# A change to a kernel

A Trainium2 kernel in raw Bass. Each change is traced through the code before it is run; then its result is given, and at the end why.

## The inputs

From the reference program:

~~~python
kernel_name = 'mk_gnn_resnorm_d2_gnn_r8_ac1039'
_drawn_inputs = setup_inputs
def setup_inputs(seed: int=0):
    np.random.seed(seed)
    _w = jnp.asarray
    def _rec_inputs():
        import jax
        import jax.numpy as jnp
        _gk = jax.random.key(seed)
        x = -0.0009044 + 1 * jax.random.normal(jax.random.fold_in(_gk, 1), (12500, 32), jnp.float32)
        src = jax.random.randint(jax.random.fold_in(_gk, 2), (400000,), 0, 12500, jnp.int32)
        dst = jax.random.randint(jax.random.fold_in(_gk, 3), (400000,), 0, 12500, jnp.int32)
        _o = jnp.argsort(dst, stable=True)
        src = src[_o]
        dst = dst[_o]
        edge_attr_32 = -9.77346e-05 + 0.999888 * jax.random.normal(jax.random.fold_in(_gk, 12), (400000, 32), jnp.float32)
        return (x, src, dst, edge_attr_32)
    x, src, dst, edge_attr_32 = _rec_inputs()
    def _L0_gnn_setup():
        import jax, jax.numpy as jnp
        import numpy as np
        N_NODES = 6250
        N_EDGES = 200000
        D_FEAT = 32
        key = jax.random.key(seed)
        k1, k2, k3, k4 = jax.random.split(key, 4)
        node_feat = jax.random.normal(k1, (N_NODES, D_FEAT), dtype=jnp.float32)
        edge_feat = jax.random.normal(k2, (N_EDGES, D_FEAT), dtype=jnp.float32)
        eps = jnp.zeros((1,), dtype=jnp.float32)
        src = jax.random.randint(k3, (N_EDGES,), 0, N_NODES, dtype=jnp.int64)
        dst = jax.random.randint(k4, (N_EDGES,), 0, N_NODES, dtype=jnp.int64)
        return {'node_feat': node_feat, 'edge_feat': edge_feat, 'eps': eps, 'src': src, 'dst': dst}
    _L0_gnn_all = _L0_gnn_setup()
    _L0_gnn_in = {k: v for k, v in _L0_gnn_all.items() if k in ('eps',)}
    del _L0_gnn_all
    def _L1_gnn_setup():
        import jax, jax.numpy as jnp
        import numpy as np
        N_NODES = 12500
        key = jax.random.key(seed)
        k1, k2, k3 = jax.random.split(key, 3)
        node_f = jax.random.normal(k1, (N_NODES, 32), dtype=jnp.float32)
        src = jax.random.randint(k2, (200000,), 0, N_NODES, dtype=jnp.int64)
        dst = jax.random.randint(k3, (200000,), 0, N_NODES, dtype=jnp.int64)
        return {'node_f': node_f, 'src': src, 'dst': dst}
    _L1_gnn_all = _L1_gnn_setup()
    _L1_gnn_in = {k: v for k, v in _L1_gnn_all.items() if k in ()}
    del _L1_gnn_all
    return {'x': x, 'src': src, 'dst': dst, 'edge_attr_32': edge_attr_32, 'L0_gnn_eps': _L0_gnn_in['eps']}
def setup_inputs(seed=0):
    import zlib
    import numpy as np
    out = dict(_drawn_inputs(seed))
    spreads = {}
    factors = {}
    for name, (base, spread) in spreads.items():
        noise = np.random.default_rng([zlib.crc32(name.encode()), seed]).standard_normal(out[name].shape)
        drawn = base * np.exp(spread * noise) if base else spread * noise
        out[name] = jnp.asarray(drawn.astype(out[name].dtype))
    for name, factor in factors.items():
        out[name] = (out[name] * factor).astype(out[name].dtype)
    return out
~~~

## The kernel

This version passes the check below. Parts that the changes do not touch are left out, as marked.

~~~python
import concourse.bass as bass
from concourse import mybir
from contextlib import ExitStack
F32, BF16, F16, I32, U32 = mybir.dt.float32, mybir.dt.bfloat16, mybir.dt.float16, mybir.dt.int32, mybir.dt.uint32
ALU = mybir.AluOpType
ACT = mybir.ActivationFunctionType
AX = mybir.AxisListType
P = 128
PARTS = 3
SPAN = 7
LN_EPS = 1e-5
ROUND = 12582912.0
def build(nc, x, src, dst, edge, eps, out, table, x1):
    N, D = x.shape
    E = src.shape[0]
    J = 25
    GE = P * J
    G = E // GE
    W = P
    C = -(-N // P)
    DE = D + 1
    D3 = PARTS * D
    TAIL = N - (P - 1) * C
    JG = 8
    JA = 16
    BANDS = [(0, P - 16), (P - 16, P - 1)]
    NC = 93
    CE0 = E - NC * GE
    NG = CE0 // (JG * P)
    KEYS = C * SPAN
    HK = KEYS // 2
    CH = 5
    CC, CS = C // 2, CH * SPAN
    HB = J // CH - 1
    BT, LT = HB * CH, CH
    HT = [13, J - 13]
    HS = [n * SPAN for n in HT]
# ... lines 38 to 41 left out
    with ExitStack() as ctx:
        def allocators(stack):
            return (lambda name, shape, dt=F32: stack.enter_context(nc.sbuf_tensor(name, shape, dt)),
                    lambda name: stack.enter_context(nc.psum_tensor(name, [P, 512], F32)))
        sb, pb = allocators(ctx)
        def sem(name):
            return ctx.enter_context(nc.semaphore(name))
# ... lines 49 to 54 left out
        ident = sb("ident", [P, P])
        fold = sb("fold", [D3, D])
# ... lines 57 to 64 left out
        eps_t = sb("eps_t", [P, 1])
        ln_eps = sb("ln_eps", [P, 1])
        acc = sb("acc", [D3, P * C + W])
        r_out = sb("r_out", [P, C])
        r_in = sb("r_in", [P, C])
        x_parts = sb("x_parts", [P, C, D3], BF16)
# ... lines 71 to 80 left out
        s_x = sem("s_x")
        s_prep = sem("s_prep")
        s_in = [sem(f"s_in{k}") for k in range(2)]
        s_mark = sem("s_mark")
# ... lines 85 to 91 stand in the diff
                self.s, self.n = s, 0
            def __call__(self, ins):
# ... lines 94 to 100 stand in the diff
            return ap.unsqueeze(1).to_broadcast([P, n, P])
        def load_indices(sp, g, n, src_d, dst_d, base_d, s):
            e0, ne = g * (n * P), n * P
            sp.dma_start(src_d, src[bass.ds(e0, ne)].rearrange("(p j) -> p j", p=P)).then_inc(s, 16)
# ... lines 105 to 107 left out
        def load_edges(sp, g, edge_d, s):
            e0 = g * GE
            sp.dma_start(edge_d.rearrange("p j d -> p (j d)"),
                         edge[bass.ds(e0, GE), :].rearrange("(p j) d -> p (j d)", p=P)).then_inc(s, 16)
        def gathers(gp, j0, j1, nodes, rows_d, src_d, s):
            for j in range(j0, j1):
                gp.indirect_dma_start(
# ... lines 115 to 122 stand in the diff
            def _(gp):
                gp.iota(iota_i[:, :], [[1, P]], base=0, channel_multiplier=0).then_inc(s_const, 1)
                gp.iota(col_i[:, :], [[0, 1]], base=0, channel_multiplier=1).then_inc(s_const, 1)
                gp.iota(keys_i, [[1, KEYS]], base=0, channel_multiplier=0).then_inc(s_const, 1)
            @block.vector
# ... lines 128 to 133 stand in the diff
                V(ve.tensor_copy(key_iota, keys_i))
                V(ve.tensor_copy(iota[:, :], iota_i[:, :]))
                V(ve.tensor_copy(iota_ps, iota_i[:, :]))
                V(ve.tensor_copy(col[:, :], col_i[:, :]))
# ... lines 138 to 173 left out
                src_t = sb("src_t", [P, 2, J], I32)
                dst_t = sb("dst_t", [P, 2, J], I32)
                base_t = sb("base_t", [P, 2, 1], I32)
                edge_t = sb("edge_t", [P, 2, J, D])
                rows = sb("rows", [P, 2, J, D])
                msg = sb("msg", [P, J, DE])
                rel = sb("rel", [P, J])
# ... lines 181 to 183 left out
                dst_hot = sb("dst_hot", [P, J, W])
# ... lines 185 to 198 left out
                first = sb("first", [J, NC])
# ... lines 200 to 212 left out
                z_rows = [[sem(f"z_rows{k}{piece}") for piece in "ab"] for k in range(2)]
# ... lines 214 to 389 left out
                    def _(gp):
                        for h in range(2):
                            gp.iota(pick_i[:, h, :], [[1, max(HT)], [0, SPAN]], base=h * HT[0], channel_multiplier=0).then_inc(s_const, 1)
                        def step(g, slot, use, building):
                            if starts(g):
                                gp.wait_ge(s_in[slot], (use + 1) * 64)
                                gp.sem_inc(s_mark, 1)
                                for piece, (j0, j1) in enumerate(HALVES):
                                    gathers(gp, j0, j1, x[:, :], rows[:, slot, :, :], src_t[:, slot, :], z_rows[slot][piece])
                        turns(gp, step)
# ... lines 400 to 434 left out
                            def sums(j0, j1):
                                for j in range(j0, j1):
                                    last = te.matmul(agg[:, :], msg[:, j, :], dst_hot[:, j, :], start=(j == 0), stop=(j == J - 1))
                                return last
# ... lines 439 to 484 left out
        def layer_1():
# ... lines 486 to 495 left out
            def within(k, lo, hi):
                return not isinstance(k, int) or lo <= k <= hi
            def up_to(k, most):
                return min(k, most) if isinstance(k, int) else k
            with ExitStack() as own:
                sb, pb = allocators(own)
                src_t = sb("src_1", [P, 2, JG], I32)
                dst_t = sb("dst_1", [P, 2, JG], I32)
                rows = sb("rows_1", [P, 2, JG, D3], BF16)
                rel = sb("rel_1", [P, JG])
                dst_hot = sb("dst_hot_1", [P, JG, W], BF16)
                hi_g = sb("hi_g1", [P, 2, LT])
                key_g = sb("key_g1", [P, 2, LT])
                hi_hot = sb("hi_hot_1", [P, 2, LT, P], BF16)
                key_hot = sb("key_hot_1", [P, 2, LT, KEYS], BF16)
# ... lines 511 to 521 stand in the diff
                l_rows = [sem(f"l_rows{k}") for k in range(2)]
                l_load = [[sem(f"l_load{k}{h}") for h in range(2)] for k in range(2)]
# ... lines 524 to 526 left out
                l_chunk = sem("l_chunk")
                l_place = sem("l_place")
# ... lines 529 to 534 stand in the diff
                l_put = sem("l_put")
                l_counts = sem("l_counts")
                l_prod = sem("l_prod")
                with nc.Block() as block:
                    @block.sync
                    def _(sp):
                        def step(k, slot, use):
                            for h in range(2):
                                if within(k, 2, NC - 1):
                                    sp.wait_ge(l_half, k * 2 + (h - 3))
                                sp.dma_start(counts[:, slot, h, 0:HB, :, :].rearrange("p q c d -> p (q c d)"),
                                             stash[h][bass.ds(k, 1), :, :].squeeze(0)).then_inc(l_load[slot][h], 16)
                        each(sp, step, NC - 1)
                    @block.gpsimd
                    def _(gp):
                        def step(k, slot, use):
                            gp.wait_ge(l_src, k + 1)
                            gp.sem_inc(s_mark, 1)
                            if within(k, 2, NG):
                                gp.wait_ge(l_sum, k - 1)
                                gp.sem_inc(s_mark, 1)
                            gathers(gp, 0, JG, table[:, :], rows[:, slot, :, :], src_t[:, slot, :], l_rows[slot])
                        each(gp, step, NG - 1)
                    @block.vector
                    def _(ve):
                        ve.sem_inc(l_moved, 1)
                        def step(k, slot, use):
# ... lines 562 to 571 left out
                            if building:
# ... lines 573 to 575 left out
                                if within(k, 2, NC - 1):
                                    ve.wait_ge(l_built, k * LT - LT)
                                ve.tensor_tensor(hi_hot[:, slot, :, :], tiles_of(iota_ps, LT), last_dim(hi_g[:, slot, :], P), ALU.is_equal)
                                for t in range(LT):
                                    last = ve.tensor_scalar(key_hot[:, slot, t, :], key_iota, key_g[:, slot, t:t + 1], None, ALU.is_equal)
# ... lines 581 to 591 stand in the diff
                                ve.tensor_tensor(dst_hot[:, :, :], tiles_of(iota_ps, JG), last_dim(rel_all[:, bass.ds(k, 1), :].squeeze(1), W),
                                                 ALU.is_equal).then_inc(l_hot, 1)
                            if placing:
# ... lines 595 to 597 left out
                                for h in range(2):
                                    last = ve.tensor_copy(slots[0:HS[h], h, :], slot_ps[0:HS[h], h * D:(h + 1) * D])
                                last.then_inc(l_place, 1)
                                first = ve.value_load(first_i[0:1, bass.ds(k - 2, 1)], min_val=0, max_val=N - 1)
                                ve.wait_ge(l_put, k - 1)
# ... lines 603 to 612 stand in the diff
                                    sc.wait_ge(l_slot, k - 1)
                                sc.activation(prod[:, :], applied[:, :], ACT.Copy).then_inc(l_prod, 1)
                            if within(k + 1, 0, NC - 1):
                                built_counts(sc, k + 1, 1 - slot)
                        def built_counts(sc, k, slot):
                            for t in range(LT):
                                sc.wait_ge(l_built, k * LT + (t + 1))
                                sc.activation(counts[:, slot, :, HB, :, t * SPAN:(t + 1) * SPAN],
                                              built[(slot * LT + t) % 2][:, :, 0:HK].rearrange("p h (c d) -> p h c d", d=SPAN), ACT.Copy).then_inc(l_counts, 1)
                        built_counts(sc, 0, 0)
                        each(sc, step, LAST)
                    @block.tensor
                    def _(te):
                        def step(k, slot, use):
                            other = 1 - slot
                            gathered = within(k, 1, NG)
                            building = within(k, 0, NC - 1)
                            applying = within(k, 1, NC)
                            placing = within(k, 2, NC + 1)
                            def build(t):
# ... lines 633 to 642 left out
                            def sum_rows():
# ... lines 644 to 647 left out
                                if within(k, 2, NG):
                                    te.wait_ge(l_added, k - 1)
# ... lines 650 to 655 stand in the diff
                                if c0 == 0:
                                    te.wait_ge(l_counts, up_to(k, NC) * LT)
                                    if within(k, 2, NC):
# ... lines 659 to 675 left out
                            def put_slots():
# ... lines 677 to 679 left out
                                for h in range(2):
                                    last = te.matmul(put, slots[0:HS[h], h, :], place_hot[0:HS[h], h, :], start=(h == 0), stop=(h == 1))
# ... lines 682 to 687 stand in the diff
                            apply(CC // 2, CC)
                            build(2)
                            apply(CC, CC + CC // 2)
                            build(3)
                            put_slots()
# ... lines 693 to 699 stand in the diff
            src_t, dst_t, rows, rel, dst_hot, agg = buffers
            v0 = V.n
            g_in, g_rows, g_v, g_a, g_pe = (sem(f"g_{what}{layer}") for what in ("in", "rows", "v", "a", "pe"))
# ... lines 703 to 705 left out
            with nc.Block() as block:
# ... lines 707 to 713 left out
                def _(sp):
                    with when_lost(sp):
                        with sp.Fori(0, groups) as g:
                            sp.wait_ge(g_v, g * VT + 1)
                            load_indices(sp, g, n, src_t[:, 0, 0:n], dst_t[:, 0, 0:n], None, g_in)
                            if layer == 0:
                                load_edges(sp, g, edge_t[:, 0, :, :], g_in)
                @block.gpsimd
                def _(gp):
                    with when_lost(gp):
                        with gp.Fori(0, groups) as g:
                            gp.wait_ge(g_in, (g + 1) * IN)
                            gp.sem_inc(s_mark, 1)
                            gathers(gp, 0, n, nodes, rows[:, 0, :, :], src_t[:, 0, :], g_rows)
# ... lines 728 to 734 stand in the diff
                            ve.tensor_copy(rel[:, 0:n], dst_t[:, 0, 0:n]).then_inc(g_v, 1)
                            if layer == 0:
                                ve.wait_ge(g_rows, (g + 1) * (16 * n))
                                ve.tensor_tensor(edge_t[:, 0, :, :], edge_t[:, 0, :, :], rows[:, 0, :, :], ALU.add).then_inc(g_v, 1)
# ... lines 739 to 749 left out
                    def _(sc):
                        with when_lost(sc):
                            with sc.Fori(0, groups) as g:
                                sc.wait_ge(g_v, g * VT + 3)
                                sc.activation(msg[:, :, 0:D], edge_t[:, 0, :, :], ACT.Relu).then_inc(g_a, 1)
                @block.tensor
                def _(te):
                    with when_lost(te):
                        with te.Fori(0, groups) as g:
                            if layer == 0:
                                te.wait_ge(g_a, g + 1)
                            else:
                                te.wait_ge(g_rows, (g + 1) * (16 * n))
                            te.sem_inc(s_mark, 1)
# ... lines 764 to 918 stand in the diff
    import concourse.bacc as _bacc
# ... lines 920 to 923 left out
    for name in _INS:
        a = _np.ascontiguousarray(inputs[name])
        arrays[f"in_{name}"] = a
        args.append(nc.dram_tensor(f"in_{name}", a.shape, _mybir.dt.from_np(a.dtype), kind="ExternalInput").ap())
# ... lines 928 to 930 left out
    table = nc.dram_tensor("table", (padded, PARTS * d), _mybir.dt.bfloat16, kind="Internal").ap()
    x1 = nc.dram_tensor("x1", (padded, d), _mybir.dt.float32, kind="Internal").ap()
# ... lines 933 to 935 left out
~~~

## The check

Each version is built for the chip and then run in the instruction-level simulator with its race detector on. The run must end, and the outputs must be finite and agree with the reference within bounds. A version can fail by a data race, a semaphore race, a deadlock, NaN or inf, wrong values, a read of memory that it has not written, or a refusal by the build. The simulator fills memory that was never written with NaN and refuses most reads of bytes that still belong to an earlier tile. The race detector takes semaphore waits and drains, with what follows from them, as order. Queue order serves between TensorE's matmuls and transposes, except in the row-tile case below; on another engine it does not order a compute instruction's write after an earlier compute instruction's read, whatever the distance. It also counts as data races, when nothing orders them, two engines on one PSUM bank and 32-partition quadrant, reads included; two matmuls from different row tiles of one tiling mode into one bank and quadrant; and two Pool instructions in which different Q7 cores both read or both write the same 16 partitions, the cores being counted from each operand's start partition. A wait on an engine's compute instruction covers its earlier compute instructions. Most reads of SBUF or PSUM bytes last written under another tensor's name are refused, padding included.

## Change 1, to the kernel above

~~~diff
--- before.py
+++ after.py
@@ -85,7 +85,6 @@
         s_v = sem("s_v")
         s_a = sem("s_a")
         s_pe = sem("s_pe")
-        s_gp = sem("s_gp")
         s_out = sem("s_out")
         class Tally:
             def __init__(self, s):
@@ -94,7 +93,7 @@
                 ins.then_inc(self.s, 1)
                 self.n += 1
                 return self.n
-        V, A, PE, GP = Tally(s_v), Tally(s_a), Tally(s_pe), Tally(s_gp)
+        V, A, PE = Tally(s_v), Tally(s_a), Tally(s_pe)
         def last_dim(ap, n):
             return ap.unsqueeze(2).to_broadcast([ap.shape[0], ap.shape[1], n])
         def tiles_of(ap, n):
@@ -115,8 +114,9 @@
                     rows_d[:, j, :], None, nodes,
                     bass.IndirectOffsetOnAxis(ap=src_d[:, j:j + 1].bitcast(U32), axis=0),
                 ).then_inc(s, 16)
-        first_layer = ctx.enter_context(ExitStack())
-        x_0 = first_layer.enter_context(nc.sbuf_tensor("x_0", [P, C, D], F32))
+        x_0 = sb("x_0", [P, C, D])
+        rstd = sb("rstd", [P, C])
+        zeros = sb("zeros", [P, 1])
         keys_i = hi_all[:, :, :].rearrange("p j g -> p (j g)")[:, 0:KEYS].bitcast(I32)
         with nc.Block() as block:
             @block.gpsimd
@@ -128,6 +128,7 @@
             def _(ve):
                 V(ve.memset(zero_bf[:, :], 0.0))
                 V(ve.memset(ones[:, :], 1.0))
+                V(ve.memset(zeros[:, :], 0.0))
                 V(ve.memset(ones_row[:, :], 1.0))
                 V(ve.memset(ln_eps[:, :], LN_EPS))
                 ve.wait_ge(s_const, 3)
@@ -511,11 +512,13 @@
                 half = CC * J * SPAN
                 counts = sb("counts", [P, 2, 2, half + 1], BF16)[:, :, :, 0:half].rearrange("p s h (q c d) -> p s h q c d", c=CC, d=CS)
                 prod = sb("prod", [D3, J * SPAN])
+                agg_sb = sb("agg_sb", [D3, W])
                 slots = sb("slots", [max(HS), 2, D])
                 place_hot = sb("place_hot", [max(HS), 2, W])
                 built = [own.enter_context(nc.psum_tensor(f"built_1{k}", [P, 2, 512], F32)) for k in range(2)]
                 applied = pb("applied")[0:D3, 0:J * SPAN]
-                agg = pb("agg_1")[0:D3, 0:W]
+                agg_bank = pb("agg_1")
+                agg, folded = agg_bank[0:D3, 0:W], agg_bank[0:D, W:2 * W]
                 small = pb("small")
                 slot_ps = small[0:max(HS), 0:2 * D]
                 put = small[0:D, 2 * D:2 * D + W]
@@ -529,6 +532,11 @@
                 l_added = sem("l_added")
                 l_moved = sem("l_moved")
                 l_sum = sem("l_sum")
+                l_copied = sem("l_copied")
+                l_folded = sem("l_folded")
+                l_clear = sem("l_clear")
+                l_root = sem("l_root")
+                l_rin = sem("l_rin")
                 l_built = sem("l_built")
                 l_half = sem("l_half")
                 l_slot = sem("l_slot")
@@ -581,11 +589,13 @@
                                 last.then_inc(l_chunk, 1)
                             if adding:
                                 base = ve.value_load(first_g[0:1, bass.ds(k - 1, 1)], min_val=0, max_val=N - 1)
-                                ve.wait_ge(l_sum, k)
+                                ve.wait_ge(l_folded, k)
+                                if isinstance(k, int) and k == 1:
+                                    ve.wait_ge(l_clear, 1)
                                 if within(k, 2, NG):
                                     ve.wait_ge(l_moved, up_to(k - 1, NC + 1))
-                                window = acc[:, bass.ds(base, W)]
-                                ve.tensor_tensor(window, window, agg[:, :], ALU.add).then_inc(l_added, 1)
+                                window = acc[0:D, bass.ds(base, W)]
+                                ve.tensor_tensor(window, window, folded, ALU.add).then_inc(l_added, 1)
                                 if within(k, 1, NG - 2):
                                     next_sources(k + 1, other)
                             if hot:
@@ -603,10 +613,23 @@
                                 ve.wait_ge(l_added, up_to(k, NG))
                                 window = acc[0:D, bass.ds(first, W)]
                                 ve.tensor_tensor(window, window, put, ALU.add).then_inc(l_moved, 1)
+                            if isinstance(k, int) and k == NC:
+                                ve.tensor_tensor(x_0[:, :, :], x_0[:, :, :], wide(rstd, 0, C), ALU.mult).then_inc(l_rin, 1)
+                                ve.wait_ge(l_root, 1)
+                                ve.reciprocal(r_in[:, :], r_in[:, :]).then_inc(l_rin, 1)
                         each(ve, step, LAST)
                     @block.scalar
                     def _(sc):
                         def step(k, slot, use):
+                            if isinstance(k, int) and k == 0:
+                                sc.activation(acc[0:D, :], zeros[0:D, 0:1].to_broadcast([D, P * C + W]), ACT.Copy).then_inc(l_clear, 1)
+                            if isinstance(k, int) and k == NC:
+                                sc.activation(r_in[:, :], r_in[:, :], ACT.Sqrt).then_inc(l_root, 1)
+                            if within(k, 1, NG):
+                                sc.wait_ge(l_sum, k)
+                                if within(k, 2, NG):
+                                    sc.wait_ge(l_folded, k - 1)
+                                sc.activation(agg_sb[:, :], agg, ACT.Copy).then_inc(l_copied, 1)
                             if within(k, 1, NC):
                                 sc.wait_ge(l_half, k * 2)
                                 if within(k, 2, NC):
@@ -650,6 +673,11 @@
                                 for j in range(JG):
                                     last = te.matmul(agg[:, :], rows[:, other, j, :], dst_hot[:, j, :], start=(j == 0), stop=(j == JG - 1))
                                 last.then_inc(l_sum, 1)
+                            def fold_rows():
+                                if not gathered:
+                                    return
+                                te.wait_ge(l_copied, k)
+                                te.matmul(folded, fold[:, :], agg_sb[:, :], start=True, stop=True).then_inc(l_folded, 1)
                             def apply(c0, c1):
                                 if not applying:
                                     return
@@ -682,6 +710,7 @@
                                 last.then_inc(l_put, 1)
                             sum_rows()
                             apply(0, CC // 2)
+                            fold_rows()
                             fold_slots()
                             build(0)
                             build(1)
@@ -693,7 +722,7 @@
                             apply(CC + CC // 2, C)
                             build(4)
                         each(te, step, LAST)
-                general_sums(1, table[:, :], CH, D3, (src_t, dst_t, rows, rel, dst_hot, agg), None, None)
+                general_sums(1, table[:, :], CH, D, (src_t, dst_t, rows, rel, dst_hot, agg), None, None)
         def general_sums(layer, nodes, n, M, buffers, edge_t, msg):
             groups = E // (n * P)
             assert groups * n * P == E
@@ -728,7 +757,7 @@
                 @block.vector
                 def _(ve):
                     with when_lost(ve):
-                        ve.memset(acc[:, :], 0.0).then_inc(g_v, 1)
+                        ve.memset(acc[0:M, :], 0.0).then_inc(g_v, 1)
                         with ve.Fori(0, groups) as g:
                             v = g * VT + 1
                             ve.wait_ge(g_in, (g + 1) * IN)
@@ -764,155 +793,243 @@
                             with te.Fori(0, C) as w:
                                 te.wait_ge(g_v, g * VT + w * 3 + (B + 2))
                                 for j in range(n):
-                                    lhs = msg[:, j, :] if layer == 0 else rows[:, 0, j, :]
-                                    last = te.matmul(agg[0:M, :], lhs, dst_hot[:, j, :], start=(j == 0), stop=(j == n - 1))
+                                    parts = [msg[:, j, :]] if layer == 0 else [rows[:, 0, j, m * D:(m + 1) * D] for m in range(PARTS)]
+                                    for m, part in enumerate(parts):
+                                        last = te.matmul(agg[0:M, :], part, dst_hot[:, j, :], start=(j + m == 0), stop=(j == n - 1 and m == len(parts) - 1))
                                 last.then_inc(g_pe, 1)
-        def in_steps(steps, loaded):
-            tallies = {"vector": V, "scalar": A, "tensor": PE, "gpsimd": GP}
-            done, ahead = dict(loaded), {engine: t.n for engine, t in tallies.items()}
-            for engine, name, _, _ in steps:
-                if engine in tallies:
-                    ahead[engine] += 1
-                    done[name] = (tallies[engine].s, ahead[engine])
-            with nc.Block() as block:
-                for engine, register in (("vector", block.vector), ("scalar", block.scalar),
-                                         ("tensor", block.tensor), ("gpsimd", block.gpsimd), ("sync", block.sync)):
-                    mine = [step for step in steps if step[0] == engine]
-                    if not mine:
-                        continue
-                    @register
-                    def _(eng, mine=mine, engine=engine):
-                        for _, name, after, issue in mine:
-                            for a in after:
-                                eng.wait_ge(*done[a])
-                            if engine in tallies:
-                                tallies[engine](issue(eng))
-                            else:
-                                issue(eng)
-        def finish(layer, x_n):
-            K, TC = (DE, 14) if layer == 0 else (D3, 5)
-            rounds = [(c, min(TC, C - c)) for c in range(0, C, TC)]
-            CUT = -(-len(rounds) // 2)
+        TC = 14
+        FR = [(c, min(TC, C - c)) for c in range(0, C, TC)]
+        CUT = 4
+        PART = [(0, CUT * TC), (CUT * TC, C)]
+        def wide(ap, c0, c1):
+            return ap[:, c0:c1].unsqueeze(2).to_broadcast([P, c1 - c0, D])
+        def finish_0():
             with ExitStack() as own:
                 sb, pb = allocators(own)
-                y = sb(f"y{layer}", [P, C, D])
-                sq = sb(f"sq{layer}", [P, C, D])
-                stat = sb(f"stat{layer}", [P, C])
-                var = sb(f"var{layer}", [P, C])
-                rstd = sb(f"rstd{layer}", [P, C])
-                scale = sb(f"scale{layer}", [P, C])
-                turn = [pb(f"turn{layer}{k}") for k in range(4)]
-                steps, loaded = [], {}
-                def add(engine, name, after, issue):
-                    steps.append((engine, name, after, issue))
-                def turned(te, k):
-                    c0, n = rounds[k]
-                    for t in range(n):
-                        c = c0 + t
-                        last = te.transpose(turn[k % 4][:, t * K:(t + 1) * K], acc[0:K, c:c + (P - 1) * C + 1:C], ident[0:K, 0:K])
-                    return last
-                def round_steps(k):
-                    c0, n = rounds[k]
-                    bank = turn[k % 4][:, 0:n * K]
-                    y_k, x_k, r_k = y[:, c0:c0 + n, :], x_n[:, c0:c0 + n, :], r_in[:, c0:c0 + n]
-                    if layer == 0:
-                        bank = bank.rearrange("p (t m) -> p t m", m=K)
-                        return [("vector", f"y {k}", [f"turned {k}", "eps"], lambda ve: ve.scalar_tensor_tensor(
-                                    y_k, x_k, eps_t[:, 0:1], bank[:, :, 0:D], ALU.mult, ALU.add)),
-                                ("vector", f"used {k}", [], lambda ve: ve.tensor_scalar(r_k, bank[:, :, D], 1.0, None, ALU.max))]
-                    return [("vector", f"used {k}", [f"turned {k}"], lambda ve: ve.tensor_reduce(
-                                y_k, bank.rearrange("p (t a f) -> p t f a", a=PARTS, f=D), AX.X, ALU.add))]
-                for k in range(len(rounds)):
-                    add("tensor", f"turned {k}", [f"used {k - 4}"] if k >= 4 else [], lambda te, k=k: turned(te, k))
-                cut = rounds[CUT][0]
-                parts = [(0, cut, CUT - 1), (cut, C, len(rounds) - 1)]
-                queues = []
-                for h, (c0, c1, last_round) in enumerate(parts):
-                    def wide(ap, c0=c0, c1=c1):
-                        return ap[:, c0:c1].unsqueeze(2).to_broadcast([P, c1 - c0, D])
-                    def of(t, c0=c0, c1=c1):
-                        return t[:, c0:c1, 0:D]
-                    def cols(t, c0=c0, c1=c1):
-                        return t[:, c0:c1]
-                    q = []
-                    def step(engine, name, after, issue, h=h, q=q):
-                        q.append((engine, f"{name} {'ab'[h]}", [f"{a} {'ab'[h]}" if isinstance(a, str) else f"{a[0]}" for a in after], issue))
-                    for k in range(h * CUT, last_round + 1):
-                        q.extend(round_steps(k))
-                    last_sums = (f"used {last_round}",)
-                    if layer == 0:
-                        step("vector", "out", [], lambda ve, cols=cols: ve.tensor_scalar(cols(r_out), cols(hist), 1.0, None, ALU.max))
-                        step("scalar", "root out", ["out"], lambda sc, cols=cols: sc.activation(cols(r_out), cols(r_out), ACT.Sqrt))
-                        step("scalar", "root in", [last_sums], lambda sc, cols=cols: sc.activation(cols(r_in), cols(r_in), ACT.Sqrt))
-                    else:
-                        step("vector", "normed", [last_sums], lambda ve, of=of, wide=wide: ve.tensor_tensor(of(y), of(y), wide(r_in), ALU.mult))
-                        step("vector", "y", ["normed", ("x_n",)], lambda ve, of=of: ve.tensor_tensor(of(y), of(y), of(x_n), ALU.add))
-                    step("vector", "total", [last_sums] if layer == 0 else ["y"], lambda ve, of=of, cols=cols: ve.tensor_reduce(cols(stat), of(y), AX.X, ALU.add))
-                    step("vector", "mean", ["total"], lambda ve, cols=cols: ve.tensor_scalar(cols(stat), cols(stat), 1.0 / D, None, ALU.mult))
-                    step("vector", "centred", ["mean"], lambda ve, of=of, wide=wide: ve.tensor_tensor(of(y), of(y), wide(stat), ALU.subtract))
-                    step("scalar", "squares", ["centred"], lambda sc, of=of: sc.activation(of(sq), of(y), ACT.Square))
-                    step("vector", "var", ["squares"], lambda ve, of=of, cols=cols: ve.tensor_reduce(cols(var), of(sq), AX.X, ALU.add))
-                    step("scalar", "deviation", ["var"], lambda sc, cols=cols: sc.activation(
-                        cols(rstd), cols(var), ACT.Sqrt, bias=ln_eps[:, 0:1], scale=1.0 / D))
-                    step("vector", "rstd", ["deviation"], lambda ve, cols=cols: ve.reciprocal(cols(rstd), cols(rstd)))
-                    if layer == 0:
-                        step("vector", "r_out", ["root out"], lambda ve, cols=cols: ve.reciprocal(cols(r_out), cols(r_out)))
-                        step("vector", "r_in", ["root in"], lambda ve, cols=cols: ve.reciprocal(cols(r_in), cols(r_in)))
-                        step("vector", "scale", ["rstd", "r_out"], lambda ve, cols=cols: ve.tensor_tensor(cols(scale), cols(rstd), cols(r_out), ALU.mult))
-                        step("vector", "left 0", ["scale"], lambda ve, of=of, wide=wide: ve.tensor_tensor(of(sq), of(y), wide(scale), ALU.mult))
-                        for n in range(PARTS):
-                            def cut(c0=c0, c1=c1, n=n):
-                                return x_parts[:, c0:c1, n * D:(n + 1) * D]
-                            step("scalar", f"part {n}", [f"left {n}"], lambda sc, of=of, cut=cut: sc.activation(cut(), of(sq), ACT.Copy))
-                            if n < PARTS - 1:
-                                step("vector", f"left {n + 1}", [f"part {n}"], lambda ve, of=of, cut=cut: ve.tensor_tensor(of(sq), of(sq), cut(), ALU.subtract))
-                        step("sync", "table", [f"part {PARTS - 1}"], lambda sp, c0=c0, c1=c1: sp.dma_start(
-                            table.rearrange("(p c) d -> p (c d)", c=C)[:, c0 * D3:c1 * D3], x_parts[:, c0:c1, :].rearrange("p c d -> p (c d)")).then_inc(s_out, 16))
-                    step("vector", "output", ["rstd"], lambda ve, of=of, wide=wide: ve.tensor_tensor(of(x_n), of(y), wide(rstd), ALU.mult))
-                    if layer == 0:
-                        step("sync", "kept", ["output"], lambda sp, c0=c0, c1=c1: sp.dma_start(
-                            x1.rearrange("(p c) d -> p (c d)", c=C)[:, c0 * D:c1 * D], x_n[:, c0:c1, :].rearrange("p c d -> p (c d)")).then_inc(s_out, 16))
-                    else:
-                        for n, (p0, p1) in enumerate(BANDS):
-                            step("sync", f"stored {n}", ["output"] if n == 0 else [], lambda sp, c0=c0, c1=c1, p0=p0, p1=p1: sp.dma_start(
-                                out[p0 * C:p1 * C, :].rearrange("(p c) d -> p (c d)", c=C)[:, c0 * D:c1 * D],
-                                x_n[p0:p1, c0:c1, :].rearrange("p c d -> p (c d)")).then_inc(s_out, 16))
-                        if c0 < TAIL:
-                            step("sync", "last stored", [], lambda sp, c0=c0, c1=min(c1, TAIL): sp.dma_start(
-                                out[(P - 1) * C + c0:(P - 1) * C + c1, :].rearrange("(p c) d -> p (c d)", p=1),
-                                x_n[P - 1:P, c0:c1, :].rearrange("p c d -> p (c d)")).then_inc(s_out, 16))
-                    queues.append(q)
-                if layer == 0:
-                    def ready(ve):
+                y = x_0
+                sq = sb("sq0", [P, C, D])
+                stat = sb("stat0", [P, C])
+                var = sb("var0", [P, C])
+                scale = sb("scale0", [P, C])
+                turn = [pb(f"turn0{k}") for k in range(4)]
+                f_turn = sem("f_turn")
+                f_used = sem("f_used")
+                f_eps = sem("f_eps")
+                f_degree = sem("f_degree")
+                f_root = sem("f_root")
+                f_stat = sem("f_stat")
+                f_centred = sem("f_centred")
+                f_squares = sem("f_squares")
+                f_var = sem("f_var")
+                f_dev = sem("f_dev")
+                f_scale = sem("f_scale")
+                f_left = sem("f_left")
+                f_part = sem("f_part")
+                f_table = sem("f_table")
+                def part_of(h, n):
+                    c0, c1 = PART[h]
+                    return x_parts[:, c0:c1, n * D:(n + 1) * D]
+                with nc.Block() as block:
+                    @block.tensor
+                    def _(te):
+                        for k, (c0, n) in enumerate(FR):
+                            if k >= 4:
+                                te.wait_ge(f_used, k - 3)
+                            for t in range(n):
+                                last = te.transpose(turn[k % 4][:, t * DE:(t + 1) * DE], acc[0:DE, c0 + t:c0 + t + (P - 1) * C + 1:C], ident[0:DE, 0:DE])
+                            last.then_inc(f_turn, 1)
+                    @block.vector
+                    def _(ve):
+                        def sums(k):
+                            c0, n = FR[k]
+                            bank = turn[k % 4][:, 0:n * DE].rearrange("p (t m) -> p t m", m=DE)
+                            ve.wait_ge(f_turn, k + 1)
+                            ve.scalar_tensor_tensor(y[:, c0:c0 + n, :], x_0[:, c0:c0 + n, :], eps_t[:, 0:1], bank[:, :, 0:D], ALU.mult, ALU.add)
+                            ve.tensor_scalar(r_in[:, c0:c0 + n], bank[:, :, D], 1.0, None, ALU.max).then_inc(f_used, 1)
+                        def mean(h):
+                            c0, c1 = PART[h]
+                            ve.wait_ge(f_used, (CUT, len(FR))[h])
+                            ve.tensor_reduce(stat[:, c0:c1], y[:, c0:c1, :], AX.X, ALU.add).then_inc(f_stat, 1)
+                            ve.wait_ge(f_stat, 2 * h + 1)
+                            ve.tensor_scalar(stat[:, c0:c1], stat[:, c0:c1], 1.0 / D, None, ALU.mult).then_inc(f_stat, 1)
+                        def centred(h):
+                            c0, c1 = PART[h]
+                            ve.wait_ge(f_stat, 2 * h + 2)
+                            ve.tensor_tensor(y[:, c0:c1, :], y[:, c0:c1, :], wide(stat, c0, c1), ALU.subtract).then_inc(f_centred, 1)
+                        def variance(h):
+                            c0, c1 = PART[h]
+                            ve.wait_ge(f_squares, h + 1)
+                            ve.tensor_reduce(var[:, c0:c1], sq[:, c0:c1, :], AX.X, ALU.add).then_inc(f_var, 1)
+                        def scaled(h):
+                            c0, c1 = PART[h]
+                            ve.wait_ge(f_dev, h + 1)
+                            ve.reciprocal(rstd[:, c0:c1], rstd[:, c0:c1]).then_inc(f_scale, 1)
+                            ve.wait_ge(f_scale, 3 * h + 2)
+                            ve.tensor_tensor(scale[:, c0:c1], rstd[:, c0:c1], r_out[:, c0:c1], ALU.mult).then_inc(f_scale, 1)
+                            ve.wait_ge(f_scale, 3 * h + 3)
+                            ve.tensor_tensor(sq[:, c0:c1, :], y[:, c0:c1, :], wide(scale, c0, c1), ALU.mult).then_inc(f_left, 1)
+                        def left(h, after_left, after_part):
+                            c0, c1 = PART[h]
+                            ve.wait_ge(f_left, after_left)
+                            ve.wait_ge(f_part, after_part)
+                            ve.tensor_tensor(sq[:, c0:c1, :], sq[:, c0:c1, :], part_of(h, 0), ALU.subtract).then_inc(f_left, 1)
+                        def last_part(h, after_left, after_part):
+                            c0, c1 = PART[h]
+                            ve.wait_ge(f_left, after_left)
+                            ve.wait_ge(f_part, after_part)
+                            ve.tensor_tensor(part_of(h, 2), sq[:, c0:c1, :], part_of(h, 1), ALU.subtract).then_inc(f_table, 1)
                         ve.wait_ge(s_x, 64)
-                        return ve.tensor_scalar(eps_t[:, :], eps_t[:, :], 2.0, None, ALU.add)
-                    add("vector", "eps", [], ready)
-                else:
-                    add("sync", "x_n", [], lambda sp: sp.dma_start(x_n[:, :, :].rearrange("p c d -> p (c d)"), x1.rearrange("(p c) d -> p (c d)", c=C)).then_inc(s_x, 16))
-                    loaded["x_n"] = (s_x, 80)
-                first, second = queues
-                ahead = sum(len(round_steps(k)) for k in range(CUT))
-                steps += first[:ahead]
-                del first[:ahead]
-                while first or second:
-                    steps += first[:1] + second[:1]
-                    del first[:1], second[:1]
-                if layer == 0:
-                    add("gpsimd", "cleared", ["output b"], lambda gp: gp.memset(acc[:, :], 0.0))
-                stores = sum(engine == "sync" and name != "x_n" for engine, name, _, _ in steps)
-                stored[0] += 16 * stores
-                def all_stored(sp, n=stored[0]):
-                    sp.wait_ge(s_out, n)
-                add("sync", "all stored", [], all_stored)
-                in_steps(steps, loaded)
-        stored = [0]
-        hist = first_layer.enter_context(nc.psum_tensor("hist", [P, 512], F32))[:, 0:C]
-        layer_0()
-        finish(0, x_0)
-        first_layer.close()
+                        ve.tensor_scalar(eps_t[:, :], eps_t[:, :], 2.0, None, ALU.add).then_inc(f_eps, 1)
+                        ve.tensor_scalar(r_out[:, :], hist[:, :], 1.0, None, ALU.max).then_inc(f_degree, 1)
+                        ve.wait_ge(f_eps, 1)
+                        for k in range(CUT - 1):
+                            sums(k)
+                        ve.wait_ge(f_root, 1)
+                        ve.reciprocal(r_out[:, :], r_out[:, :]).then_inc(f_scale, 1)
+                        sums(CUT - 1)
+                        mean(0)
+                        sums(CUT)
+                        centred(0)
+                        for k in range(CUT + 1, len(FR)):
+                            sums(k)
+                        mean(1)
+                        variance(0)
+                        centred(1)
+                        scaled(0)
+                        variance(1)
+                        left(0, 1, 1)
+                        scaled(1)
+                        last_part(0, 2, 2)
+                        left(1, 3, 3)
+                        last_part(1, 4, 4)
+                    @block.scalar
+                    def _(sc):
+                        def squares(h):
+                            c0, c1 = PART[h]
+                            sc.wait_ge(f_centred, h + 1)
+                            sc.activation(sq[:, c0:c1, :], y[:, c0:c1, :], ACT.Square).then_inc(f_squares, 1)
+                        def deviation(h):
+                            c0, c1 = PART[h]
+                            sc.wait_ge(f_var, h + 1)
+                            sc.activation(rstd[:, c0:c1], var[:, c0:c1], ACT.Sqrt, bias=ln_eps[:, 0:1], scale=1.0 / D).then_inc(f_dev, 1)
+                        def part(h, n, after_left):
+                            c0, c1 = PART[h]
+                            sc.wait_ge(f_left, after_left)
+                            sc.activation(part_of(h, n), sq[:, c0:c1, :], ACT.Copy).then_inc(f_part, 1)
+                        sc.wait_ge(f_degree, 1)
+                        sc.activation(r_out[:, :], r_out[:, :], ACT.Sqrt).then_inc(f_root, 1)
+                        squares(0)
+                        deviation(0)
+                        squares(1)
+                        part(0, 0, 1)
+                        deviation(1)
+                        part(0, 1, 2)
+                        part(1, 0, 3)
+                        part(1, 1, 4)
+                    @block.sync
+                    def _(sp):
+                        for h, (c0, c1) in enumerate(PART):
+                            sp.wait_ge(f_table, h + 1)
+                            sp.dma_start(table.rearrange("(p c) d -> p (c d)", c=C)[:, c0 * D3:c1 * D3],
+                                         x_parts[:, c0:c1, :].rearrange("p c d -> p (c d)")).then_inc(s_out, 16)
+                        sp.wait_ge(s_out, 32)
+        def finish_1():
+            with ExitStack() as own:
+                sb, pb = allocators(own)
+                x_n = x_0
+                y = sb("y1", [P, C, D])
+                sq = sb("sq1", [P, C, D])
+                stat = sb("stat1", [P, C])
+                var = sb("var1", [P, C])
+                turn = [pb(f"turn1{k}") for k in range(4)]
+                h_turn = sem("h_turn")
+                h_used = sem("h_used")
+                h_stat = sem("h_stat")
+                h_centred = sem("h_centred")
+                h_squares = sem("h_squares")
+                h_var = sem("h_var")
+                h_dev = sem("h_dev")
+                h_rstd = sem("h_rstd")
+                h_done = sem("h_done")
+                with nc.Block() as block:
+                    @block.tensor
+                    def _(te):
+                        for k, (c0, n) in enumerate(FR):
+                            if k >= 4:
+                                te.wait_ge(h_used, k - 3)
+                            for t in range(n):
+                                last = te.transpose(turn[k % 4][:, t * D:(t + 1) * D], acc[0:D, c0 + t:c0 + t + (P - 1) * C + 1:C], ident[0:D, 0:D])
+                            last.then_inc(h_turn, 1)
+                    @block.vector
+                    def _(ve):
+                        def normed(k):
+                            c0, n = FR[k]
+                            ve.wait_ge(h_turn, k + 1)
+                            ve.tensor_tensor(y[:, c0:c0 + n, :], turn[k % 4][:, 0:n * D].rearrange("p (t m) -> p t m", m=D),
+                                             wide(r_in, c0, c0 + n), ALU.mult).then_inc(h_used, 1)
+                        def mean(h):
+                            c0, c1 = PART[h]
+                            ve.wait_ge(h_used, (CUT, len(FR))[h])
+                            ve.tensor_tensor(y[:, c0:c1, :], y[:, c0:c1, :], x_n[:, c0:c1, :], ALU.add).then_inc(h_stat, 1)
+                            ve.wait_ge(h_stat, 3 * h + 1)
+                            ve.tensor_reduce(stat[:, c0:c1], y[:, c0:c1, :], AX.X, ALU.add).then_inc(h_stat, 1)
+                            ve.wait_ge(h_stat, 3 * h + 2)
+                            ve.tensor_scalar(stat[:, c0:c1], stat[:, c0:c1], 1.0 / D, None, ALU.mult).then_inc(h_stat, 1)
+                        def centred(h):
+                            c0, c1 = PART[h]
+                            ve.wait_ge(h_stat, 3 * h + 3)
+                            ve.tensor_tensor(y[:, c0:c1, :], y[:, c0:c1, :], wide(stat, c0, c1), ALU.subtract).then_inc(h_centred, 1)
+                        def variance(h):
+                            c0, c1 = PART[h]
+                            ve.wait_ge(h_squares, h + 1)
+                            ve.tensor_reduce(var[:, c0:c1], sq[:, c0:c1, :], AX.X, ALU.add).then_inc(h_var, 1)
+                        def result(h):
+                            c0, c1 = PART[h]
+                            ve.wait_ge(h_dev, h + 1)
+                            ve.reciprocal(rstd[:, c0:c1], rstd[:, c0:c1]).then_inc(h_rstd, 1)
+                            ve.wait_ge(h_rstd, h + 1)
+                            ve.tensor_tensor(x_n[:, c0:c1, :], y[:, c0:c1, :], wide(rstd, c0, c1), ALU.mult).then_inc(h_done, 1)
+                        for k in range(CUT):
+                            normed(k)
+                        mean(0)
+                        normed(CUT)
+                        centred(0)
+                        for k in range(CUT + 1, len(FR)):
+                            normed(k)
+                        variance(0)
+                        mean(1)
+                        result(0)
+                        centred(1)
+                        variance(1)
+                        result(1)
+                    @block.scalar
+                    def _(sc):
+                        for h, (c0, c1) in enumerate(PART):
+                            sc.wait_ge(h_centred, h + 1)
+                            sc.activation(sq[:, c0:c1, :], y[:, c0:c1, :], ACT.Square).then_inc(h_squares, 1)
+                            sc.wait_ge(h_var, h + 1)
+                            sc.activation(rstd[:, c0:c1], var[:, c0:c1], ACT.Sqrt, bias=ln_eps[:, 0:1], scale=1.0 / D).then_inc(h_dev, 1)
+                    @block.sync
+                    def _(sp):
+                        stores = 0
+                        for h, (c0, c1) in enumerate(PART):
+                            sp.wait_ge(h_done, h + 1)
+                            for p0, p1 in BANDS:
+                                sp.dma_start(out[p0 * C:p1 * C, :].rearrange("(p c) d -> p (c d)", c=C)[:, c0 * D:c1 * D],
+                                             x_n[p0:p1, c0:c1, :].rearrange("p c d -> p (c d)")).then_inc(s_out, 16)
+                                stores += 1
+                            if c0 < TAIL:
+                                t1 = min(c1, TAIL)
+                                sp.dma_start(out[(P - 1) * C + c0:(P - 1) * C + t1, :].rearrange("(p c) d -> p (c d)", p=1),
+                                             x_n[P - 1:P, c0:t1, :].rearrange("p c d -> p (c d)")).then_inc(s_out, 16)
+                                stores += 1
+                        sp.wait_ge(s_out, 32 + 16 * stores)
+        with nc.psum_tensor("hist", [P, 512], F32) as hist_bank:
+            hist = hist_bank[:, 0:C]
+            layer_0()
+            finish_0()
         layer_1()
-        with nc.sbuf_tensor("x_1", [P, C, D], F32) as x_1:
-            finish(1, x_1)
+        finish_1()
 _INS = ['x', 'src', 'dst', 'edge_attr_32', 'L0_gnn_eps']
 def kernel(**inputs):
     import numpy as _np
~~~

### Trace

1. Hunks in order.
- `s_gp` and its tally go.
- `x_0` becomes permanent; `rstd` [P,98] and `zeros` [P,1] are new, with a memset for `zeros`.
- `layer_1` gains `agg_sb`, the view `folded` in columns 128..255 of bank `agg_1`, and the semaphores `l_copied`, `l_folded`, `l_clear`, `l_root`, `l_rin`.
- Vector adds `folded` to `acc[0:D]`. At k = NC it scales `x_0` and inverts `r_in`.
- Scalar clears `acc[0:D]`, roots `r_in` and copies `agg`. TensorE gets `fold_rows`.
- `general_sums` takes M = D for layer 1, sums three parts into one group and clears `acc[0:M]`.
- `in_steps` and `finish` give way to the handwritten `finish_0` and `finish_1`, with semaphores `f_*` and `h_*`. The x1 round trip goes.

2. Constants: C = 98, KEYS = 686, NC = 93. CE0 = 400000 - 93*3200 = 102400, so NG = 100. FR has 7 rounds of 14 columns, CUT = 4, PART = [(0,56),(56,98)].

3. Does the fold share a bank unsafely? At step k TensorE ends the agg group and increments `l_sum`. Scalar passes `sc.wait_ge(l_sum, k)`, copies and increments `l_copied`. TensorE passes `te.wait_ge(l_copied, k)` and writes `folded`; Vector passes `ve.wait_ge(l_folded, k)` and reads it. The next agg group at k+1 has `te.wait_ge(l_added, k - 1)` read with k+1, so it waits for l_added >= k. Each of the three engines is done with the bank before the next enters. The fold's start flag clears the bank's written bits, but by then the agg group is complete and copied. `agg_sb` is rewritten only after `l_folded` k-1. Shapes: fold [96,32] and agg_sb [96,128] give [32,128]. Sound.

4. Is `acc` cleared before use? Scalar at k = 0 writes `acc[0:D, :]` from `zeros`, which the vector memset writes in the first block. Vector's first add at k = 1 waits `l_clear` >= 1. Later windows follow through `l_folded` and `l_moved`, and `put` follows `l_added`. The body of `each` is left out; `within` treats a non-integer k as satisfying every bound, so k = 0, 1 and k = 93 must be unrolled integers for the passing code to make sense. At k = 93 Vector waits `l_root` before inverting `r_in`, and the block's end orders both ahead of `finish_1`.

5. Space. `x_0` adds 12544 bytes per partition during `layer_1`, `agg_sb` 512 and `rstd` 392. Known layer 1 parts: counts 2*2*8576*2 = 68608, key_hot 13720, rows 3072, hi_hot 2560, dst_hot 2048, and about 3 KB of small ones. Permanent parts: acc 50688, x_parts 18816, x_0 12544. The shapes of `hi_all` and its neighbours are left out, so the total cannot be formed; a refusal for space cannot be shown. PSUM in `layer_1` keeps its 4 + 3 banks, as `folded` lies inside one already held.

6. `finish_0`, first part. TensorE fills banks 0..3, then at k = 4 waits `f_used` >= 1. Vector increments `f_eps`, `f_degree`, then passes `f_eps` 1. Sums 0..2 wait `f_turn` 1..3. Scalar waits `f_degree` 1, roots `r_out` and increments `f_root`. Vector passes `f_root` 1, and `ve.reciprocal(r_out[:, :], r_out[:, :]).then_inc(f_scale, 1)` puts f_scale at 1. A row of 14*33 = 462 columns fits a bank.

7. Means. `mean(0)` waits `f_used` 4, which sums(3) gives. It takes `f_stat` to 1, waits 1, goes to 2. `centred(0)` waits 2. `mean(1)` waits `f_used` 7, goes to 3, waits 2*1+1 = 3, goes to 4; `centred(1)` waits 4. Two increments per half against a stride of 2 agree. In-place `y = x_0` uses matching elements, and the centring write comes after the wait on the reduce that read it.

8. Does `f_scale` count the same way? The lines of `scaled(h)` are:
- `ve.reciprocal(rstd...).then_inc(f_scale, 1)`
- `ve.wait_ge(f_scale, 3 * h + 2)`
- `ve.tensor_tensor(scale...).then_inc(f_scale, 1)`
- `ve.wait_ge(f_scale, 3 * h + 3)`
- `ve.tensor_tensor(sq...).then_inc(f_left, 1)`

h = 0 begins with f_scale = 1. The reciprocal makes 2, the wait for 2 passes, scale makes 3, the wait for 3 passes, and the product goes to `f_left`, not `f_scale`. So one half adds 2 while the thresholds step by 3.

9. h = 1: the start value is 3. The reciprocal makes 4. The next line waits for 3*1+2 = 5. The increment that would give 5 belongs to the scale product behind that wait on the same Vector queue. A search for other increments of `f_scale`: the `r_out` reciprocal occurs once, before `sums(CUT - 1)`; Scalar increments only `f_root`, `f_squares`, `f_dev`, `f_part`; TensorE and sync touch none. Nobody supplies the fifth.

10. What stands around it. Vector order is left(0,1,1), then scaled(1). Scalar's `part(0, 1, 2)` passes since `left(0)` makes f_left 2, then `part(1, 0, 3)` waits for 3, which the stuck Vector never gives. Sync waits `f_table` 1, which `last_part(0)` after scaled(1) would give. All stop.

11. Could a race be met earlier? `sq` half 0 is rewritten in scaled(0) after its variance read; the chain f_var, Scalar, f_dev 1 orders that. `left(0)` waits `f_left` 1 and `f_part` 1, so part 0's read of sq is complete. The write of `rstd` by Scalar reaches Vector through f_dev. The removed Pool clear of `acc` leaves no wait behind in the printed lines. No earlier fault appears.

12. `finish_1`, briefly: `h_stat` has three increments per half and thresholds 3h+1, 3h+2, 3h+3, which agree. The stride of 3 there matches its count; in `finish_0` it does not.

13. Weighing: the wait for 5 with a reachable maximum of 4 is certain on every schedule, in the first layer's finish. An SBUF overflow in `layer_1` stays only possible. The forecast is a hang.

Verdict before the run: it deadlocks (chance of passing: 3 in 100).

### Result

The version deadlocked.

~~~text
DeadlockException: Deadlock detected!
simulate(): machine quiescent with 9 timeline(s) still parked — deadlock:
  Core 0: DVE waits for an instruction of its own.
  The program has branches, so an instruction said to be still to come may never run.
  Core 0: DVE is stuck at I-3653 (TensorTensor, kernel.py:868): f_scale (Sem144) is 4 and must be >= 5. DVE I-3653 (TensorTensor, kernel.py:868) would add 1, but DVE is stuck at it.
  Core 0: PE is stuck at I-3699 (EventSemaphore, just before kernel.py:663): barrier_Pool_Activation_PE_DVE_SP_release (Sem97) is 0 and must be >= 1. PL I-3706 (EventSemaphore) would add 4, but comes 1 instruction after I-3705, where PL is stuck; 3 more instructions would add to it.
  Core 0: PL is stuck at I-3705 (EventSemaphore): barrier_Pool_Activation_PE_DVE_SP_gather (Sem96) is 1 and must be >= 4. DVE I-3700 (Drain, just after kernel.py:880) would add 1, but comes 9 instructions after I-3653, where DVE is stuck; 14 more instructions would add to it.
  Core 0: SP is stuck at I-3688 (DMACopy, kernel.py:933): f_table (Sem147) is 0 and must be >= 1. DVE I-3658 (TensorTensor, kernel.py:880) would add 1, but comes 3 instructions after I-3653, where DVE is stuck; 1 more instruction would add to it.
  Core 0: ACT is stuck at I-3682 (Activation, kernel.py:918
~~~

## Trying a fix

Steps 8 and 9 found it: DVE's `f_scale (Sem144) is 4 and must be >= 5` is `ve.wait_ge(f_scale, 3 * h + 2)` at h = 1, ahead of the scale product at I-3653. The thresholds must step by 2, as the increments do; other stages' counts agree.

~~~diff
--- before.py
+++ after.py
@@ -865,7 +865,7 @@
                             ve.wait_ge(f_dev, h + 1)
                             ve.reciprocal(rstd[:, c0:c1], rstd[:, c0:c1]).then_inc(f_scale, 1)
-                            ve.wait_ge(f_scale, 3 * h + 2)
+                            ve.wait_ge(f_scale, 2 * h + 2)
                             ve.tensor_tensor(scale[:, c0:c1], rstd[:, c0:c1], r_out[:, c0:c1], ALU.mult).then_inc(f_scale, 1)
-                            ve.wait_ge(f_scale, 3 * h + 3)
+                            ve.wait_ge(f_scale, 2 * h + 3)
                             ve.tensor_tensor(sq[:, c0:c1, :], y[:, c0:c1, :], wide(scale, c0, c1), ALU.mult).then_inc(f_left, 1)
                         def left(h, after_left, after_part):
~~~

The thresholds become 2 and 3, then 4 and 5, each reached by the increment just before it, so the products still wait for their reciprocals. The message comes from a simulation, so the build accepted the space. `f_left`, `f_part` and the `h_*` counts agree. What remains is the unreached `layer_1`: its left-out lines and the body of `each`, on which the new fold and the k = NC work rest, could hide a race or wrong value. Passing is likely. Chance of passing: 87 in 100.

The patched version deadlocked.

~~~text
DeadlockException: Deadlock detected!
simulate(): machine quiescent with 21 timeline(s) still parked — deadlock:
  core 0 I-3823: parked on SemWait { wait: SyncWait { sync_type: semaphore, id: 154, ant_name: Some("l_src"), wait_mode: sem_ge_reg, wait_value: None, wait_reg: Some("Pool_tmp_3820") }, receive_overhead_ns: 8 }
  core 0 I-4144: parked on SemWait { wait: SyncWait { sync_type: semaphore, id: 163, ant_name: Some("l_folded"), wait_mode: sem_ge_imm, wait_value: Some(1), wait_reg: None }, receive_overhead_ns: 11 }
  core 0 I-4598: parked on SemWait { wait: SyncWait { sync_type: semaphore, id: 167, ant_name: Some("l_built"), wait_mode: sem_ge_imm, wait_value: Some(6), wait_reg: None }, receive_overhead_ns: 8 }
  core 0 I-4600: parked on DeviceAcquire { device: Engine { engine: Activation, component: WAIT_STAGE }, role: OTHER, parts: DeviceParts { mask: 65535, mode: 0 } }
[cut]
~~~

### A second try, on top of the first

The first fault is gone: the run is past `f_scale`, and one it hid shows in `layer_1`. The cut message has Activation waiting for `l_built` 6. With LT = 5 that is `built_counts(sc, k + 1, 1 - slot)` in Scalar's step 0, needing `build(0)` of TensorE's step 1. TensorE's step 1 runs `fold_rows()` first, which waits `l_copied` 1. The change put that copy in Scalar's step 1, behind the `l_built` wait. So `l_folded` stays 0 and Vector's wait for 1 never ends. The copy for k + 1 must precede `built_counts` for k + 1. A fold after `build(4)` would likely close another ring: `put_slots` follows Vector's placing, itself behind `l_folded`. The copy is therefore moved.

~~~diff
--- before.py
+++ after.py
@@ -626,9 +626,4 @@
                             if isinstance(k, int) and k == NC:
                                 sc.activation(r_in[:, :], r_in[:, :], ACT.Sqrt).then_inc(l_root, 1)
-                            if within(k, 1, NG):
-                                sc.wait_ge(l_sum, k)
-                                if within(k, 2, NG):
-                                    sc.wait_ge(l_folded, k - 1)
-                                sc.activation(agg_sb[:, :], agg, ACT.Copy).then_inc(l_copied, 1)
                             if within(k, 1, NC):
                                 sc.wait_ge(l_half, k * 2)
@@ -636,4 +631,9 @@
                                     sc.wait_ge(l_slot, k - 1)
                                 sc.activation(prod[:, :], applied[:, :], ACT.Copy).then_inc(l_prod, 1)
+                            if within(k + 1, 1, NG):
+                                sc.wait_ge(l_sum, k + 1)
+                                if within(k + 1, 2, NG):
+                                    sc.wait_ge(l_folded, k)
+                                sc.activation(agg_sb[:, :], agg, ACT.Copy).then_inc(l_copied, 1)
                             if within(k + 1, 0, NC - 1):
                                 built_counts(sc, k + 1, 1 - slot)
~~~

Scalar's step k now copies group k + 1 once `l_sum` reaches k + 1. That sum needs `l_added` k from Vector's step k, not a later Scalar instruction, so the ring opens. Steps 0 to 99 give the 100 copies, and `agg_sb` is still rewritten only after `l_folded` k. The waits in left-out lines, likely for `l_prod` and `l_slot`, could close another ring, and `finish_1` has not run. Passing remains likely. Chance of passing: 85 in 100.

The patched version passed the check.

The pass confirms both mends together: every wait was met, with no race or wrong value found, in a run not made on a chip. The patch cures the second fault and keeps the fold. `built_counts` for k + 1 now stands behind the copy and its `l_sum` wait, but this adds no real restraint if TensorE's builds of step k + 1 supply those counts: they already follow `fold_rows()` of that step, which waits for the same copy. That `build(0)` supplies `l_built` 6, and the ring foreseen through `put_slots`, rested on left-out lines; no run tried that alternative.

## Why change 1 failed

The first rule comes from the code's count: a wait needs an increment that can run before it. Before the change, `in_steps` took the threshold for each compute step from the tally of the very step waited for, so count and wait could not drift apart there. The handwritten formula with stride 3 lost that.

The second rule concerns two in-order queues that wait on each other: what one waits for must not stand, on the other, behind a wait that only a later instruction of the first can meet. TensorE folds before it builds, so Scalar has to copy before it takes that step's counts, although the code files those counts under Scalar's previous step. Before the change Vector added `agg` straight after `l_sum`, so TensorE's builds did not wait for a copy of that step's sum by Scalar.

The Trainium skill's page on debugging hangs names an unsatisfiable set of semaphore waits as a cause of kernel hangs, so a chip would hang too (not run).

The trace in hindsight. The forecast of a hang was right. Steps 8 and 9 decided it, and they hold. Step 3 followed the fold's data and bank but did not lay Scalar's order within a step beside TensorE's, so its closing word "Sound" is false for the waits, and the second hang went unseen behind the first. Step 4 rested on the left-out body of `each`, and step 5 left the SBUF total open because shapes are not printed. The build went through, which settles the space doubt. The patched version's pass bears out the bank order of step 3 and the unrolling assumed in step 4, with the copy at its new place.

To carry over. When generated waits are rewritten by hand as formulas in a loop index, count the increments each pass really makes on that semaphore and compare with the formula's stride, running the second pass and not only the first. When a change adds a handoff between two queues, also lay both queues' orders side by side, including work that one of them issues a step ahead.
